# A change to a kernel

A Trainium2 kernel in raw Bass for eight cores. Each change is traced through the code before it is run; then its result is given, and at the end why.

## The inputs

The reference program's inputs, by name, type and shape, before any split over the cores:

~~~text
L0_attn_hidden_states: float32 [4, 512, 512]
L0_attn_Wq: float32 [512, 512]
L0_attn_Wkv: float32 [512, 32]
L0_attn_Wo: float32 [512, 512]
L0_ffn_route_w: float32 [8, 512]
L0_ffn_A: float32 [8, 16, 512]
L0_ffn_Bw: float32 [8, 512, 16]
L1_attn_w_qkv: float32 [1536, 512]
L1_attn_b_qkv: float32 [1536]
L1_attn_w_out: float32 [512, 512]
L1_attn_b_out: float32 [512]
L1_ffn_W_base: float32 [512, 512]
L1_ffn_b_base: float32 [512]
L1_ffn_lora_A: float32 [16, 8, 512]
L1_ffn_lora_B: float32 [16, 512, 8]
L1_ffn_router_W: float32 [16, 512]
L1_ffn_router_b: float32 [16]
L1_ffn_domain_prior: float32 [16]
L1_ffn_active: int32 [4]
~~~

## The kernel

This version passes the check below. Parts that the changes do not touch are left out, as marked.

~~~python
from contextlib import ExitStack
import numpy as np
import concourse.bass as bass
from concourse import mybir
F32 = mybir.dt.float32
F32R = mybir.dt.float32r
BF16 = mybir.dt.bfloat16
I32 = mybir.dt.int32
ALU = mybir.AluOpType
ACT = mybir.ActivationFunctionType
AX = mybir.AxisListType
CORES = 8
P = 128
BATCH, SEQ, D = 4, 512, 512
SHARERS = CORES // BATCH
KC = D // P
QT = SEQ // P
OWN = P // SHARERS
OWN_SEQ = SEQ // SHARERS
OT = OWN_SEQ // P
HEADS, HD = 32, 16
E0, R0 = 8, 16
E1, A1, R1 = 16, 4, 8
Z1 = A1 * R1
EPS = 1e-5
MASKED = -1e30
SCORE_SCALE = HD ** -0.5
RSQRT_MAGIC = 1597463007.0
SIGN_BIT = -2.0 ** 31
UH = 4
UNITS = HEADS // UH
CH = P // HD
CHUNKS = HEADS // CH
STACKS = 3
# ... lines 35 to 37 left out
KV_COLS = V0 + HD
GATED = E0 * R0 + E0
PICKED = Z1 + A1
GROUPS = [(0, 1), (2, 3)]
OWN_GROUPS = [(0,), (1,)]
OTHERS = {"s": "select", "p": "pick", "c": "cut", "k": "project", "n": "rest"}
START_ORDER = "AABsABBAAAcBBpABkB"
MIDDLE_ORDER = "nAABABABBAAABBABABAABABABABBABkB"
LAST_ORDER = "nAABABABABABBAB"
BUSY = {("b_", "T", 0): 6, ("c_", "T", 0): 6, ("c_", "T", 2): 10, ("c_", "z", 0): 8, ("c_", "z", 2): 2,
# ... lines 48 to 50 left out
def merged(steps, groups, order):
    at = {g: iter(steps) for g in "AB"}
    for g in order:
        if g in at:
            yield next(at[g]), groups["AB".index(g)]
        else:
            yield (OTHERS[g], ""), ()
def steps_of(tag, names):
    return [(tag, n) for n in names]
class Attention:
    def __init__(self, tag, own_k, width, groups, half, pieces, views, done_with, first):
        self.first = first
        self.tag, self.own_k, self.width, self.half = tag, own_k, width, half
        self.queries = width * QT
        self.rows = self.queries // P
# ... lines 66 to 76 left out
        self.at = {item: i for i, item in enumerate(order)}
        self.max_at = {item: i for i, item in enumerate(x for x in order if x[0] == "A")}
    def keys(self, g):
        qt = self.groups[g][0]
        return (qt + 1) * P * (QT // self.rows)
# ... lines 82 to 86 left out
ATT1 = Attention(
    "h_", True, OWN,
    [(0, (0, 1)), (0, (2, 3))] + [(1, (j,)) for j in range(UH)], 4,
    [(kt, (0, 1, 2, 3)) for kt in range(QT)],
    (2, 2, 4, 4), (1, 2, 3, 4), 7)
def macaron(nc, w, out):
    ctx = ExitStack()
    def sb(name, shape, dt=F32, c=ctx):
        return c.enter_context(nc.sbuf_tensor(name, shape, dt))
    def ps(name, shape, dt=F32):
        return ctx.enter_context(nc.psum_tensor(name, shape, dt))
    def sem(name):
        return ctx.enter_context(nc.semaphore(name))
    def sems(tag, names):
        return {n: sem(tag + n) for n in names.split()}
    def split(name, shape, c=ctx):
        return sb(name + "_high", shape, F32R, c), sb(name + "_low", shape, F32R, c)
    def dram(name, shape):
        return nc.dram_tensor(name, shape, F32, kind="Internal").ap()
    with ctx:
# ... lines 107 to 133 left out
        def shared(first, then):
            made = []
            sizes = [sum(4 * int(np.prod(s[1:])) for _, s, _ in each) for each in (first, then)]
            with ExitStack() as c:
                made.append([sb(n, s, t, c) for n, s, t in first])
            with ExitStack() as c:
                made.append([sb(n, s, t, c) for n, s, t in then])
            sb(first[0][0] + "_place", [P, max(sizes) // 4])
            return made
        def pair(name, shape):
            return [(name + "_high", shape, F32R), (name + "_low", shape, F32R)]
# ... lines 145 to 147 left out
        (q_parts0,), (q_parts1, k_parts1) = shared([("q_parts0", [P, 4, SEQ], F32R)],
                                                   [("q_parts1", [P, 4, OWN_SEQ], F32R), ("k_parts1", [P, 4, SEQ], F32R)])
        (xhat,), (oT, den) = shared([("xhat", [P, QT, D], F32)], [("oT", [P, 2, SEQ], F32), ("den", [P, 2, SEQ], F32)])
        (xT, wh, whT), probs = shared([("xT", [P, KC, SEQ], F32), ("wh", [P, QT, E0 * R0], F32), ("whT", [P, QT, P], F32)],
                                      [("probs0", [P, UH, SEQ], F32), ("probs1", [P, UH, SEQ - P], F32)])
        (k_all, kv_first, vv0), (vv1,) = shared(
            [("k_all", [P, SEQ], F32R), ("kv_first", [KV_COLS, SEQ], F32R), ("vv0", [P, QT, HD, 2], F32)],
            [("vv1", [P, QT, HEADS, HD, 2], F32)])
        (q0, kv0, o0), kv1 = shared([("w_q0", full, F32), ("w_kv0", [P, KC, KV_COLS], F32), ("w_o0", full, F32)],
                                    pair("w_v1", full) + pair("w_k1", full))
        w_v1, w_k1 = kv1[0:2], kv1[2:4]
        half_w = [P, KC, D // 2]
        first, then = shared(
            pair("w_q0", full) + pair("w_kv0", [P, KC, KV_COLS])
            + [(f"Qs0_{i}", [P, UH, SEQ], F32R) for i in range(STACKS)] + pair("w_o0", full)
            + [("staged", half_w, F32)] + pair("cut", half_w),
            pair("w_base", full) + [("gap", [P, D + P], F32)]
            + [(f"Qs1_{i}", [P, UH, OWN_SEQ], F32R) for i in range(STACKS)]
            + [(f"Ks1_{i}", [P, UH, SEQ], F32R) for i in range(STACKS)] + pair("w_q1", full))
        w_q0, w_kv0, Qs0, w_o0, staged, cut = first[0:2], first[2:4], first[4:7], first[7:9], first[9], first[10:12]
        w_base, Qs1, Ks1, w_q1 = then[0:2], then[3:6], then[6:9], then[9:11]
        w_o1 = w_v1
        act_i, act_f, act_n = sb("act_i", [P, A1], I32), sb("act_f", [P, A1]), sb("act_n", [P, A1])
        row_i, row_f = sb("row_i", [P, 2], I32), sb("row_f", [P, 2])
        rank_i, rank_f = sb("rank_i", [P, R1], I32), sb("rank_f", [P, R1])
        iota_i, part_i, part_f = sb("iota_i", [P, E0], I32), sb("part_i", [P, 1], I32), sb("part_f", [P, 1])
        sel_e, sel_r, sel_er = sb("sel_e", [P, A1]), sb("sel_r", [P, R1]), sb("sel_er", [P, A1, R1])
        sel_e16 = sb("sel_e16", [E1, A1])
        (lora_a, lora_b), (o_raw,) = shared([("lora_a", [P, D], F32), ("lora_b", [P, D], F32)], [("o_raw", [P, 2, SEQ], F32)])
        (rout,), (wzT,) = shared([("rout", [E1, D], F32)], [("wzT", [Z1 + 1, QT, P], F32)])
        rb, prior, lprior = sb("rb", [E1, 1]), sb("prior", [E1, 1]), sb("lprior", [E1, 1])
        bias_bc, ones16 = sb("bias_bc", [E1, P]), sb("ones16", [E1, P])
        Y = [ps(f"Y{t}", [P, 512]) for t in range(QT)]
        pS = [ps(f"S{i}", [P, 2, 512]) for i in range(2)]
        Z = [pS[t // 2][:, t % 2, :] for t in range(QT)]
        turning, pO = Y[0:3], Y[3]
        spread_q = {"m_": dram("spread_q0", (CHUNKS, 2 + 2 * HD, CH, SEQ)),
                    "h_": dram("spread_q1", (CHUNKS, 2 + 2 * HD, CH, OWN_SEQ))}
        spread_k = dram("spread_k", (CHUNKS, 2 * HD, CH, SEQ))
        inv_dram = {"m_": dram("inv0", (CHUNKS, CH, SEQ)), "h_": dram("inv1", (CHUNKS, CH, OWN_SEQ))}
        cut_dram = {n: dram(n + "_cut", (2, P, KC, D)) for n in ("w_q1", "w_o1")}
        got_x = [sem(f"got_x{t}") for t in range(QT)]
        got_raw0 = [sem("got_" + n) for n in ("wkv0", "wq0", "wo0")]
        got_ffn0, got_key_rows, got_pos, got_rows, got_raw1, got_bias = (
            sem(n) for n in ("got_ffn0", "got_key_rows", "got_pos", "got_rows", "got_raw1", "got_bias"))
        iotas, made_masks, zeroed, rounded, keys_in = (
            sem(n) for n in ("iotas", "made_masks", "zeroed", "rounded", "keys_in"))
        high0, low0, masks, s_pick, prior_log, picked, pick_read, pick_low = (
            sem(n) for n in ("high0", "low0", "masks", "s_pick", "prior_log", "picked", "pick_read", "pick_low"))
        got_staged, split1, cut_stored = sem("got_staged"), sem("split1"), sem("cut_stored")
        cut_in = {n: sem(n + "_in") for n in cut_dram}
        zeroed1, keys1_in, ones_in, own_in, stored = (
            sem(n) for n in ("zeroed1", "keys1_in", "ones_in", "own_in", "stored"))
        ln_names = "s_ln xhat xt_ready xt_high "
        F = {"a_": sems("ab_", ln_names + "up_done s_gate wh_done wt_ready wt_done y_ready x_done"),
             "c_": sems("cd_", ln_names + "xt_low z_ready s_gate s_mix lg_done ex_done wz_done wt_ready wt_done y_ready x_done"),
             "p_": sems("pq_", ln_names + "xt_low v_ready v_done")}
        F.update({"b_": F["a_"], "d_": F["c_"], "q_": F["p_"]})
        def nth(tag, t):
            return t + 1 + (QT if tag in ("b_", "d_", "q_") else 0)
        AT = {}
        for at in (ATT0, ATT1):
            s = sems(at.tag, "proj hi_done lo_done ready bank_read s_split max_split rows_out max_in s_ready exp_done pv_done o_done "
                             "gathered inverted inv_out inv_in norm_done s_norm out_done x_done " + ("s_bias" if at.own_k else "kv_in v_in v_ready v_read"))
            s["spread_out"] = [sem(f"{at.tag}spread_out{i}") for i in range(2)]
            s["loaded"] = [sem(f"{at.tag}loaded{i}") for i in range(STACKS)]
            s["packed"] = [sem(f"{at.tag}packed{i}") for i in range(2)]
            AT[at.tag] = s
        HEAD0 = [("Q", 0), ("K", 0)] + [("Q", c) for c in range(1, CHUNKS)]
        HEAD1 = [(kind, c) for c in range(CHUNKS) for kind in "KQ"]
        BANKS0 = [Z[0], Z[3], Z[1], Z[2], Y[3]]
        BANKS1 = [Z[0], Z[2], Z[1], Z[3], Y[3]]
        START = steps_of("a_", FFN0) + steps_of("p_", ("ln", "T"))
        MIDDLE = [("m_", "out")] + steps_of("b_", FFN0) + steps_of("c_", FFN1) + steps_of("q_", ("ln", "T", "V"))
        LAST = [("h_", "out")] + steps_of("d_", FFN1)
        TURNS = len(turning)
        EARLY_KEYS = (0, 2)
        EARLY = 2
        def tile_of(t):
            return slice(t * P, (t + 1) * P)
        def x_of(tag):
            return x_own if tag == "d_" else x
        def head_items(at):
            return HEAD1 if at.own_k else HEAD0
        def head_bank(at, i):
            return (BANKS1 if at.own_k else BANKS0)[i % len(BANKS0)]
        def part(at, kind, c, i):
            return chunk_parts(at, kind, c)[:, i, :]
        def chunk_parts(at, kind, c):
            parts = q_parts0 if not at.own_k else q_parts1 if kind == "Q" else k_parts1
            return parts[:, 2 * (c % 2):2 * (c % 2) + 2, :]
        def scores_view(at, i):
            kt, heads = at.pieces[i]
            buf, each, wide = pS[i % 2], at.views[kt], at.queries - kt * at.width
            if len(heads) == each:
                return buf[:, 0, 0:each * wide].rearrange("p (j w) -> p j w", w=wide)
            if each == 1:
                return buf[:, :, 0:wide]
            return buf[:, :, 0:each * wide].rearrange("p i (j w) -> p i j w", w=wide)
        def probs_of(at, kt, heads):
            view = probs[kt % 2][:, heads[0]:heads[-1] + 1, 0:at.queries - kt * at.width]
            each = at.views[kt]
            return view if each in (1, len(heads)) else view.rearrange("p (i j) w -> p i j w", j=each)
        def item_read(eng, at, item):
            s = AT[at.tag]
            if item[0] == "M":
                eng.wait_ge(s["rows_out"], item[1] + 1)
            else:
                eng.wait_ge(s["bank_read"], at.max_at[item] + 1)
        def stack_loaded(eng, at, n):
            loads = 4 if at.own_k else 2
            eng.wait_ge(AT[at.tag]["loaded"][n % STACKS], (n // STACKS + 1) * loads * 16)
        def store_parts(eng, at, i, kind, c):
            eng.wait_ge(AT[at.tag]["lo_done"], i + 1)
            dst = spread_q[at.tag][c, 2:, :, :] if kind == "Q" else spread_k[c]
            eng.dma_start(dst.rearrange("(i d) h t -> (d h) i t", i=2), chunk_parts(at, kind, c).bitcast(F32)
                          ).then_inc(AT[at.tag]["spread_out"][c % 2], 16)
        def queries(at, n):
            return (Qs1 if at.own_k else Qs0)[n % STACKS]
        def keys(at, n, j, rows, cols):
            return Ks1[n % STACKS][0:rows, j, cols] if at.own_k else k_all[0:rows, cols]
        with nc.Block() as block:
            @block.tensor
            def _(pe):
                def products(dst, factors, start=True, stop=True):
                    for i, (a, b) in enumerate(factors):
                        last = pe.matmul(dst, a, b, start=start and i == 0, stop=stop and i == len(factors) - 1)
                    return last
                def thrice(a, b, chunks=range(KC)):
                    found = []
                    for k in chunks:
                        (ah, al_), (bh, bl) = a(k), b(k)
                        found += [(ah, bh), (ah, bl), (al_, bh)]
                    return found
                def act_cols(cols):
                    return lambda k: (act_high[:, k, cols], act_low[:, k, cols])
                def keep_busy(count):
                    for _ in range(count):
                        pe.matmul(Z[3].rearrange("p (k q) -> p k q", q=P), identb[:],
                                  identb[:].unsqueeze(1).broadcast_to([P, 512 // P, P]), start=True, stop=True)
                def turn_rows(tag, t):
                    s = F[tag]
                    keep_busy(BUSY.get((tag, "T", t), 0))
                    pe.wait_ge(s["xhat"], nth(tag, t))
                    for k in range(KC):
                        last = pe.transpose(Y[t][:, k * P:(k + 1) * P], xhat[:, t, k * P:(k + 1) * P], ident[:])
                    last.then_inc(s["xt_ready"], 1)
                def up(tag, t):
                    s = F[tag]
                    if tag == "a_" and t == 0:
                        pe.wait_ge(got_ffn0, 32)
                    pe.wait_ge(s["xt_high"], nth(tag, t))
                    products(Y[t][:, 0:GATED], [(xT[:, k, tile_of(t)], w_ar0[:, k, :]) for k in range(KC)]
                             ).then_inc(s["up_done"], 1)
                def turn_gated(tag, t):
                    s = F[tag]
                    pe.wait_ge(s["wh_done"], nth(tag, t))
                    pe.transpose(Y[t][:, 0:P], wh[:, t, :], ident[:]).then_inc(s["wt_ready"], 1)
                def down(tag, t):
                    s = F[tag]
                    pe.wait_ge(s["wt_done"], nth(tag, t))
                    pe.matmul(Y[t][:], whT[:, t, :], w_b0[:], start=True, stop=True).then_inc(s["y_ready"], 1)
                def low_rank(tag, t):
                    s = F[tag]
                    keep_busy(BUSY.get((tag, "z", t), 0))
                    if tag == "c_" and t == 0:
                        pe.wait_ge(pick_low, 1)
                        pe.wait_ge(pick_read, 3)
                    pe.wait_ge(s["xt_high"], nth(tag, t))
                    pe.wait_ge(s["xt_low"], nth(tag, t))
                    products(Z[t][:, 0:PICKED], thrice(act_cols(tile_of(t)), lambda k: (w_z1[0][:, k, :], w_z1[1][:, k, :]))
                             ).then_inc(s["z_ready"], 1)
                def base(tag, t):
                    if tag == "c_" and t == 0:
                        pe.wait_ge(split1, SPLIT_AT["w_base"])
                    products(Y[t][:], thrice(act_cols(tile_of(t)), lambda k: (w_base[0][:, k, :], w_base[1][:, k, :])), stop=False)
                def turn_mixed(tag, t):
                    s = F[tag]
                    pe.wait_ge(s["wz_done"], nth(tag, t))
                    pe.transpose(Z[t][0:Z1, 0:P], wz[:, t, :], ident[:]).then_inc(s["wt_ready"], 1)
                def experts(tag, t):
                    s = F[tag]
                    pe.wait_ge(s["wt_done"], nth(tag, t))
                    pe.matmul(Y[t][:], wzT[:, t, :], w_b1[:], start=False, stop=True).then_inc(s["y_ready"], 1)
                def values_of_tile(tag, t):
                    s = F[tag]
                    if t == 0:
                        pe.wait_ge(split1, SPLIT_AT["w_v1"])
                    pe.wait_ge(s["xt_high"], nth(tag, t))
                    pe.wait_ge(s["xt_low"], nth(tag, t))
                    products(Y[t][:], thrice(act_cols(tile_of(t)), lambda k: (w_v1[0][:, k, :], w_v1[1][:, k, :]))
                             ).then_inc(s["v_ready"], 1)
                def output(at, t, chunks):
                    s, weights = AT[at.tag], w_o1 if at.own_k else w_o0
                    pe.wait_ge(s["norm_done"], chunks[-1] + 1 + (t if chunks[-1] == CHUNKS - 1 else 0))
                    if chunks[0] == 0:
                        if t == QT - 1:
                            pe.wait_ge(s["o_done"], UNITS)
                        if t == 0:
                            for item in at.items[-TURNS:]:
                                item_read(pe, at, item)
                            if at.own_k:
                                pe.wait_ge(cut_in["w_o1"], 2 * KC * 16)
                            else:
                                pe.wait_ge(high0, 3)
                                pe.wait_ge(low0, 3)
                    last = products(Y[t][:], thrice(act_cols(tile_of(t)), lambda k: (weights[0][:, k, :], weights[1][:, k, :]), chunks),
                                    start=chunks[0] == 0, stop=chunks[-1] == CHUNKS - 1)
                    if chunks[-1] == CHUNKS - 1:
                        last.then_inc(s["out_done"], 1)
                run = {"T": turn_rows, "up": up, "down": down, "z": low_rank, "base": base, "experts": experts, "V": values_of_tile}
                def step(tag, name, tiles):
                    for t in tiles:
                        if name == "turn":
                            (turn_gated if tag in ("a_", "b_") else turn_mixed)(tag, t)
                        elif name == "out":
                            output(ATT0 if tag == "m_" else ATT1, t, range(CHUNKS - 1, CHUNKS))
                        elif name in run:
                            run[name](tag, t)
                def project(at, i, kind, c, tokens=slice(0, SEQ)):
                    s = AT[at.tag]
                    cols = slice(c * P, (c + 1) * P)
                    if not at.own_k:
                        weights = w_kv0 if kind == "K" else w_q0
                        cols = slice(0, KV_COLS) if kind == "K" else cols
                    else:
                        weights = w_k1 if kind == "K" else w_q1
                    if at.own_k and kind == "Q":
                        moving = lambda k: tuple(a[:, k, :].rearrange("p (t q) -> p t q", q=P)[:, :, 0:OWN] for a in (act_high, act_low))
                        tokens = slice(0, at.queries)
# ... lines 378 to 385 left out
                def max_scores(at, n, lo, hi):
                    s = AT[at.tag]
                    for g in range(lo, hi):
# ... lines 389 to 393 left out
                        qt, heads = at.groups[g]
                        wide, mask = at.keys(g), causal_own if at.own_k else causal
                        masked = SHARERS * P if at.own_k else P
                        view = turning[at.at[item] % 3][:, 0:len(heads) * wide].rearrange("p (h k) -> p h k", k=wide)
                        for i, j in enumerate(heads):
# ... lines 399 to 403 left out
                def max_rows(at, n):
                    s, item = AT[at.tag], ("M", n)
                    pe.wait_ge(s["max_split"], n + 1)
                    item_read(pe, at, at.items[at.at[item] - 3])
                    for qt in range(at.rows):
                        last = pe.transpose(turning[at.at[item] % 3][0:2 * UH, tile_of(qt)],
                                            nm_parts[:, qt].rearrange("p i h -> p (i h)").bitcast(F32), ident[:])
                    last.then_inc(s["ready"], 1)
                def scores(at, n, i):
# ... lines 413 to 418 left out
                    each, wide = at.views[kt], at.queries - kt * at.width
                    together = 1 if at.own_k else each
                    for a in range(0, len(heads), each):
                        bank = pS[i % 2][:, a // each, 0:each * wide].rearrange("p (j w) -> p j w", w=wide)
# ... lines 423 to 430 left out
                def values(at, n, kt):
                    s, NP = AT[at.tag], len(at.pieces)
                    pe.wait_ge(s["exp_done"], n * NP + at.done_with[kt])
                    if kt == 0 and n > 0:
                        pe.wait_ge(s["o_done"], n)
                    for j in range(UH):
                        v = (vv1[:, kt, n * UH + j] if at.own_k else vv0[:, kt]).rearrange("p d s -> p (d s)")
                        last = pe.matmul(pO[32 * j:32 * (j + 1), kt * at.width:at.queries], v,
                                         probs[kt % 2][:, j, 0:at.queries - kt * at.width],
                                         start=kt == 0, stop=kt == QT - 1)
                    last.then_inc(s["pv_done"], 1)
                def gather(at, n):
                    s, r = AT[at.tag], (n % 2) * UH * HD
                    pe.wait_ge(s["o_done"], n + 1)
                    for i, bank in enumerate(Z[0:2]):
                        last = pe.matmul(bank[r:r + UH * HD, 0:at.queries], ident[:, i:P:2], o_raw[:, n % 2, 0:at.queries],
                                         start=True, stop=True)
                    last.then_inc(s["gathered"], 1)
                def units(at):
                    G, NP, s = len(at.groups), len(at.pieces), AT[at.tag]
                    mid = (at.half + G + 1) // 2
                    max_scores(at, 0, TURNS if at.own_k else 0, G)
                    max_rows(at, 0)
                    max_scores(at, 1, 0, at.half)
# ... lines 455 to 498 left out
                def pick_active():
                    pe.wait_ge(s_pick, PICKS)
                    for k in range(KC):
                        pe.matmul(Z[0][:, k * PICKED:k * PICKED + Z1], lora_a[:, k * P:(k + 1) * P],
                                  sel_er[:].rearrange("p a r -> p (a r)"), start=k == 0, stop=True, skip_group_check=True)
                        last = pe.matmul(Z[0][:, k * PICKED + Z1:(k + 1) * PICKED], rout[:, k * P:(k + 1) * P], sel_e16[:],
                                         start=False, stop=True, skip_group_check=True)
                    last.then_inc(picked, 1)
                    pe.matmul(Z[1][0:Z1, :], sel_er[:].rearrange("p a r -> p (a r)"), lora_b[:], start=True, stop=True).then_inc(picked, 1)
                    pe.matmul(Z[2][:, 0:A1], bias_bc[:], sel_e16[:], start=True, stop=True).then_inc(picked, 1)
# ... lines 509 to 545 left out
                for (tag, name), tiles in merged(MIDDLE, GROUPS, MIDDLE_ORDER):
                    step(tag, name, tiles)
                    if tag == "project":
# ... lines 549 to 551 left out
                        for i in EARLY_KEYS:
                            project(ATT1, i, *HEAD1[i], first_half)
                s = AT["h_"]
                pe.wait_ge(split1, SPLIT_AT["w_k1"])
                pe.wait_ge(cut_in["w_q1"], 32)
# ... lines 557 to 569 left out
            def _(act):
                def take_rows(tag, t):
                    s = F[tag]
                    act.wait_ge(s["xt_ready"], nth(tag, t))
                    act.copy((xT if tag in ("a_", "b_") else act_high)[:, :, tile_of(t)],
                             Y[t][:].rearrange("p (k q) -> p k q", k=KC)).then_inc(s["xt_high"], 1)
                def take_turned(tag, t):
                    s = F[tag]
                    act.wait_ge(s["wt_ready"], nth(tag, t))
                    if tag in ("a_", "b_"):
                        act.copy(whT[:, t, :], Y[t][:, 0:P]).then_inc(s["wt_done"], 1)
                    else:
                        act.copy(wzT[0:Z1, t, :], Z[t][0:Z1, 0:P]).then_inc(s["wt_done"], 1)
                def take_values(tag, t):
                    s = F[tag]
                    act.wait_ge(s["v_ready"], t + 1)
                    act.copy(vv1[:, t, :, :, 0], Y[t][:].rearrange("p (h d) -> p h d", h=HEADS)).then_inc(s["v_done"], 1)
                def exp_logits(tag, t):
                    s = F[tag]
                    act.wait_ge(s["lg_done"], nth(tag, t))
                    act.activation(ex[:, t, :], lg[:, t, :], ACT.Exp, bias=nm[:, t:t + 1],
                                   accum_out=sm[:, t:t + 1]).then_inc(s["ex_done"], 1)
                run = {"V": take_values, "T": take_rows, "turn": take_turned, "z": exp_logits}
                def step(tag, name, tiles):
                    for t in tiles:
                        if name in run:
                            run[name](tag, t)
                def high(at, i, kind, c):
                    s = AT[at.tag]
                    act.wait_ge(s["proj"], i + 1)
                    if not at.own_k and kind == "K":
                        act.copy(kv_first[0:3 * HD, :], head_bank(at, i)[0:3 * HD, :]).then_inc(s["hi_done"], 1)
                        act.copy(kv_first[V0:KV_COLS, :].bitcast(F32), head_bank(at, i)[V0:KV_COLS, :]).then_inc(s["v_in"], 1)
                        return
                    if c >= 2:
                        act.wait_ge(s["spread_out"][c % 2], (2 if at.own_k else 1) * 16)
                    src = head_bank(at, i)[:, 0:at.queries if kind == "Q" else SEQ]
                    if at.own_k:
                        col = c + (CHUNKS if kind == "K" else 0)
                        act.activation(part(at, kind, c, 0), src, ACT.Identity, bias=b_qk1[:, col:col + 1]).then_inc(s["hi_done"], 1)
                    else:
                        act.copy(part(at, kind, c, 0), src).then_inc(s["hi_done"], 1)
                def copy_max(at, n):
                    s = AT[at.tag]
                    if n > 0:
                        act.wait_ge(s["max_in"], n * 16)
                    act.wait_ge(s["ready"], at.at[("M", n)] + 1)
                    act.copy(nm_rows[:, 0:at.queries], turning[at.at[("M", n)] % 3][0:2 * UH, 0:at.queries]).then_inc(s["rows_out"], 1)
                def exps(at, n, i):
                    s, NP = AT[at.tag], len(at.pieces)
                    kt, heads = at.pieces[i]
                    if n * QT + kt >= 2:
                        act.wait_ge(s["pv_done"], n * QT + kt - 1)
                    act.wait_ge(s["s_ready"], n * NP + i + 1)
                    act.activation(probs_of(at, kt, heads), scores_view(at, i), ACT.Exp, scale=SCORE_SCALE).then_inc(s["exp_done"], 1)
# ... lines 625 to 666 left out
            def _(dve):
                V_SCALE = (1024.0 / 27.0) ** 2
                LN = 9
                def norm(tag, tiles):
                    s, G = F[tag], len(tiles)
                    base = (nth(tag, tiles[0]) - 1) * LN
                    def each(i, op):
                        for j, t in enumerate(tiles):
                            if i:
                                dve.wait_ge(s["s_ln"], base + (i - 1) * G + j + 1)
                            op(t, ln_ve[:, t:t + 1], ln_y[:, t:t + 1], ln_a[:, t:t + 1]).then_inc(s["s_ln"], 1)
                    def statistics(t, v, y, a):
                        if tag == "a_":
                            dve.wait_ge(got_x[t], 16)
                        elif tag in ("b_", "d_"):
                            dve.wait_ge(AT["m_" if tag == "b_" else "h_"]["x_done"], t + 1)
                        else:
                            before = {"p_": "a_", "c_": "b_", "q_": "c_"}[tag]
                            dve.wait_ge(F[before]["x_done"], nth(before, t))
                        return dve.bn_stats(stats[:, t, :], x_of(tag)[:, t, :])
# ... lines 687 to 700 left out
                def low_rows(tag, tiles):
                    if tag in ("a_", "b_"):
                        return
                    s = F[tag]
                    for t in tiles:
                        dve.wait_ge(s["xt_high"], nth(tag, t))
                        dve.tensor_tensor(act_low[:, :, tile_of(t)], Y[t][:].rearrange("p (k q) -> p k q", k=KC),
                                          act_high[:, :, tile_of(t)].bitcast(F32), ALU.subtract).then_inc(s["xt_low"], 1)
# ... lines 709 to 711 left out
                    def each(i, op):
                        for j, t in enumerate(tiles):
                            if i:
                                dve.wait_ge(s["s_gate"], base + (i - 1) * G + j + 1)
                            else:
                                dve.wait_ge(s["up_done"], nth(tag, t))
                            op(t, Y[t][:, E0 * R0:GATED], mx[:, t:t + 1], pick[:, t:t + 1]).then_inc(s["s_gate" if i < 4 else "wh_done"], 1)
# ... lines 719 to 725 left out
                def add_half(tag, tiles):
                    s = F[tag]
                    for t in tiles:
                        xt = x_of(tag)[:, t, :]
                        dve.wait_ge(s["y_ready"], nth(tag, t))
                        dve.scalar_tensor_tensor(xt, Y[t][:], 0.5, xt, ALU.mult, ALU.add).then_inc(s["x_done"], 1)
                def logits(tag, tiles):
                    s = F[tag]
                    for t in tiles:
                        dve.wait_ge(s["z_ready"], nth(tag, t))
                        dve.tensor_tensor(lg[:, t, :], Z[t][:, Z1:PICKED], gate_b[:], ALU.add).then_inc(s["s_gate"], 1)
                    for t in tiles:
                        dve.wait_ge(s["s_gate"], nth(tag, t))
                        dve.tensor_reduce(nm[:, t:t + 1], lg[:, t, :], AX.X, ALU.max, negate=True).then_inc(s["lg_done"], 1)
# ... lines 740 to 753 left out
                def add_output(tag, tiles):
                    s = AT[tag]
                    for t in tiles:
                        xt = (x_own if tag == "h_" else x)[:, t, :]
                        dve.wait_ge(s["out_done"], t + 1)
                        if tag == "h_":
                            dve.wait_ge(s["s_bias"], t + 1)
                        dve.tensor_tensor(xt, Y[t][:], xt, ALU.add).then_inc(s["x_done"], 1)
# ... lines 762 to 764 left out
                def low(at, i, kind, c):
                    s = AT[at.tag]
                    dve.wait_ge(s["hi_done"], i + 1)
                    if not at.own_k and kind == "K":
                        rows = kv_first[2 * HD:3 * HD, :]
                        dve.tensor_tensor(rows, head_bank(at, i)[2 * HD:3 * HD, :], rows.bitcast(F32), ALU.subtract).then_inc(s["lo_done"], 1)
                        return
                    src, h = head_bank(at, i)[:, 0:at.queries if kind == "Q" else SEQ], part(at, kind, c, 0).bitcast(F32)
                    if at.own_k:
                        col = c + (CHUNKS if kind == "K" else 0)
                        dve.scalar_tensor_tensor(part(at, kind, c, 1), src, b_qk1[:, col:col + 1], h, ALU.add, ALU.subtract
# ... lines 776 to 778 left out
                def maxima(at, n, lo, hi):
                    s = AT[at.tag]
                    for g in range(lo, hi):
                        item = ("A", n, g)
                        dve.wait_ge(s["ready"], at.at[item] + 1)
                        if g == 0 and n > 0:
                            dve.wait_ge(s["max_split"], n)
                        qt, heads = at.groups[g]
                        m, wide = len(heads), at.keys(g)
                        dve.tensor_reduce(neg_max[:, qt, heads[0]:heads[0] + m],
                                          turning[at.at[item] % 3][:, 0:m * wide].rearrange("p (h k) -> p h k", h=m),
                                          AX.X, ALU.max, negate=True).then_inc(s["bank_read"], 1)
                def split_max(at, n):
                    s = AT[at.tag]
                    h, l = nm_parts[:, 0:at.rows, 0, :], nm_parts[:, 0:at.rows, 1, :]
                    item_read(dve, at, ("A", n, len(at.groups) - 1))
                    if n > 0:
                        dve.wait_ge(s["ready"], at.at[("M", n - 1)] + 1)
                    dve.tensor_copy(h, neg_max[:, 0:at.rows, :]).then_inc(s["s_split"], 1)
                    dve.wait_ge(s["s_split"], n + 1)
                    dve.tensor_tensor(l, neg_max[:, 0:at.rows, :], h.bitcast(F32), ALU.subtract).then_inc(s["max_split"], 1)
                def normalise_rest(at):
                    for t in range(at.rows // 2, at.rows):
                        normalise_last(at, t)
                def invert_sums(at, c):
                    s = AT[at.tag]
                    for i in range(2):
                        dve.wait_ge(s["packed"][i], (c + 1) * 32)
                    view = sums[:, c % 2, 0:at.queries // HD]
                    dve.reciprocal(view, view).then_inc(s["inverted"], 1)
                def normalise(at, c, src, cols, inverses, k):
# ... lines 810 to 812 left out
                    dve.wait_ge(s["s_norm"], k + 1)
                    if at.own_k:
                        dve.tensor_scalar(h, o, b_v1[:, c:c + 1], None, ALU.add).then_inc(s["s_norm"], 1)
                        dve.wait_ge(s["s_norm"], k + 2)
# ... lines 817 to 821 left out
                def normalise_chunk(at, c):
                    dve.wait_ge(AT[at.tag]["inv_in"], (c + 1) * 16)
                    cols = slice(0, at.queries)
                    normalise(at, c, oT[:, c % 2, cols], cols, 0, 2 * c)
                def normalise_last(at, t):
                    s, c, k, cols = AT[at.tag], CHUNKS - 1, 2 * (CHUNKS - 1) + 3 * t, tile_of(t)
                    dve.wait_ge(s["gathered"], 2)
                    dve.reciprocal(den[:, 1, cols], Z[1][:, cols]).then_inc(s["s_norm"], 1)
                    dve.wait_ge(s["s_norm"], k + 1)
                    normalise(at, c, Z[0][:, cols], cols, 1, k + 1)
                def units(at):
# ... lines 833 to 838 left out
                    for n in range(UNITS):
# ... lines 840 to 844 left out
                        if n % 2 == 1 and n >= 3:
                            normalise_chunk(at, (n - 3) // 2)
                        if at.own_k and 2 <= n < 2 + OT:
                            if n == 2:
                                dve.wait_ge(own_in, QT * 16)
# ... lines 850 to 857 left out
                    def one(ins):
                        nonlocal k
                        ins.then_inc(s_pick, 1)
                        k += 1
                        dve.wait_ge(s_pick, k)
# ... lines 863 to 870 left out
                    one(dve.tensor_scalar(row_i[:, 1:2], part_i[:], R1 - 1, None, ALU.bitwise_and))
                    one(dve.tensor_copy(row_f[:], row_i[:]))
                    one(dve.tensor_copy(part_f[:], part_i[:]))
                    one(dve.tensor_copy(rank_f[:], rank_i[:]))
                    one(dve.tensor_scalar(sel_e[:], act_f[:], row_f[:, 0:1], None, ALU.is_equal))
                    one(dve.tensor_scalar(sel_r[:], rank_f[:], row_f[:, 1:2], None, ALU.is_equal))
                    one(dve.tensor_tensor(sel_er[:], sel_e[:].unsqueeze(2).broadcast_to([P, A1, R1]),
                                          sel_r[:].unsqueeze(1).broadcast_to([P, A1, R1]), ALU.mult))
                    one(dve.tensor_scalar(sel_e16[:], act_f[0:E1, :], part_f[0:E1, :], None, ALU.is_equal))
                    dve.wait_ge(prior_log, 1)
                    one(dve.tensor_tensor(rb[:], rb[:], lprior[:], ALU.add))
                    one(dve.tensor_scalar(bias_bc[:], ones16[:], rb[:, 0:1], None, ALU.mult))
                    assert k == PICKS
                def low_picked():
                    dve.wait_ge(pick_read, 1)
                    dve.tensor_tensor(w_z1[1][:].rearrange("p k m -> p (k m)"), Z[0][:, 0:KC * PICKED],
                                      w_z1[0][:].rearrange("p k m -> p (k m)").bitcast(F32), ALU.subtract).then_inc(pick_low, 1)
                dve.wait_ge(iotas, 3)
                dve.tensor_scalar(number8[:], iota_i[:], float(-E0), None, ALU.add).then_inc(masks, 1)
                dve.wait_ge(masks, 1)
                for (tag, name), tiles in merged(START, GROUPS, START_ORDER):
                    run.get(name, nothing)(tag, tiles)
                    if tag == "select":
                        picks()
                    if tag == "pick":
                        low_picked()
                dve.wait_ge(got_pos, 2 * 16)
                dve.tensor_scalar(causal[:], pos_row[:, 0:P], pos_col[:, 0:1], MASKED, ALU.is_gt, ALU.mult).then_inc(masks, 1)
                dve.tensor_scalar(causal_t[:], pos_row[:, 0:P], pos_col[:, 0:1], MASKED, ALU.is_lt, ALU.mult).then_inc(masks, 1)
                dve.tensor_scalar(causal_own[:], pos_row[:], pos_col[:, 1:2], MASKED, ALU.is_gt, ALU.mult).then_inc(masks, 1)
                s = AT["m_"]
                for i in range(ATT0.first):
                    if i == 2:
                        dve.wait_ge(s["v_ready"], 1)
                        dve.tensor_copy(vv0[:, :, :, 0], Z[3][:, 0:QT * HD].rearrange("p (t d) -> p t d", t=QT)).then_inc(s["v_read"], 1)
                    low(ATT0, i, *HEAD0[i])
                units(ATT0)
                for (tag, name), tiles in merged(MIDDLE, GROUPS, MIDDLE_ORDER):
                    if tag == "rest":
                        normalise_rest(ATT0)
                    run.get(name, nothing)(tag, tiles)
                for i in range(ATT1.first):
                    low(ATT1, i, *HEAD1[i])
                units(ATT1)
                for (tag, name), tiles in merged(LAST, OWN_GROUPS, LAST_ORDER):
                    if tag == "rest":
                        normalise_rest(ATT1)
                    run.get(name, nothing)(tag, tiles)
            @block.gpsimd
            def _(pool):
                places = {"w_v1": w_v1, "w_k1": w_k1, "w_base": w_base}
                def half_cols(i):
                    return slice(HALVES[i][1] * (D // 2), (HALVES[i][1] + 1) * (D // 2))
                def load_half(i):
                    pool.dma_start(staged[:], w[HALVES[i][0]].rearrange("(c p) m -> p c m", p=P)[:, :, half_cols(i)]).then_inc(got_staged, 16)
                def split_half(i):
                    name, cols = HALVES[i][0], half_cols(i)
                    cuts = sum(n not in places for n, _ in HALVES[:i])
                    if name in places:
                        h, l = (p[:, :, cols] for p in places[name])
                    else:
                        h, l = cut[0][:], cut[1][:]
                        if cuts:
                            pool.wait_ge(cut_stored, cuts * 32)
                    if name == "w_base":
                        pool.wait_ge(AT["m_"]["proj"], len(HEAD0))
                    pool.wait_ge(got_staged, (i + 1) * 16)
                    pool.tensor_copy(h, staged[:]).then_inc(split1, 1)
                    pool.wait_ge(split1, 2 * i + 1)
                    pool.tensor_tensor(l, staged[:], h.bitcast(F32), ALU.subtract).then_inc(split1, 1)
                    pool.wait_ge(split1, 2 * i + 2)
                    if i + 1 < len(HALVES):
                        load_half(i + 1)
                    if name not in places:
                        for p in range(2):
                            pool.dma_start(cut_dram[name][p, :, :, cols], cut[p][:].bitcast(F32)).then_inc(cut_stored, 16)
                pool.memset(ident[:], 0.0).then_inc(zeroed, 1)
                pool.memset(identb[:], 0.0).then_inc(zeroed, 1)
                pool.iota(part_i[:], [[0, 1]], base=0, channel_multiplier=1).then_inc(iotas, 1)
                pool.iota(rank_i[:], [[1, R1]], base=0, channel_multiplier=0).then_inc(iotas, 1)
                pool.iota(iota_i[:], [[1, E0]], base=0, channel_multiplier=0).then_inc(iotas, 1)
                pool.wait_ge(zeroed, 2)
                for m in (ident, identb):
                    pool.affine_select(out=m[:], in_=m[:], compare_op=ALU.not_equal, fill=1.0, base=0,
                                       pattern=[[-1, P]], channel_multiplier=1).then_inc(made_masks, 1)
                pool.memset(ones16[:], 1.0).then_inc(made_masks, 1)
                for m in [k_all] + list(Qs0):
                    pool.memset(m[:].bitcast(F32), 0.0).then_inc(zeroed, 1)
                pool.memset(vv0[:, :, :, 1], 1.0).then_inc(ones_in, 1)
                load_half(0)
                pool.wait_ge(got_key_rows, 16)
                pool.tensor_copy(key_rows_r[:], key_rows[:]).then_inc(rounded, 1)
                split_half(0)
                for i, (m, (h, l)) in enumerate(((kv0, w_kv0), (q0, w_q0))):
                    pool.wait_ge(high0, i + 1)
                    pool.tensor_tensor(l[:], m[:], h[:].bitcast(F32), ALU.subtract).then_inc(low0, 1)
                pool.wait_ge(got_raw0[2], 16)
                pool.tensor_copy(w_o0[0][:], o0[:]).then_inc(high0, 1)
                pool.wait_ge(high0, 3)
                pool.tensor_tensor(w_o0[1][:], o0[:], w_o0[0][:].bitcast(F32), ALU.subtract).then_inc(low0, 1)
                pool.wait_ge(low0, 3)
                for i in range(1, len(HALVES)):
                    split_half(i)
                pool.wait_ge(AT["m_"]["out_done"], QT)
                for m in Ks1 + Qs1:
                    pool.memset(m[:].bitcast(F32), 0.0).then_inc(zeroed1, 1)
                for t in range(QT):
                    pool.memset(vv1[:, t, :, :, 1], 1.0).then_inc(ones_in, 1)
                for i, (kind, c) in enumerate(HEAD1):
                    if kind == "K" and c >= 2:
                        pool.wait_ge(AT["h_"]["loaded"][c - 1], 4 * 16)
                    store_parts(pool, ATT1, i, kind, c)
            @block.sync
            def _(sp):
                def chunks(name):
                    return w[name].rearrange("(c p) m -> p c m", p=P)
                def load_stack(at, n):
                    s, c, h = AT[at.tag], n // 2, (n % 2) * UH
                    sp.wait_ge(s["spread_out"][c % 2], (2 if at.own_k else 1) * (c // 2 + 1) * 16)
                    if n >= STACKS:
                        sp.wait_ge(s["s_ready"], (n - STACKS + 1) * len(at.pieces))
                    def load(stack, src, row, lo, hi):
                        sp.dma_start(stack[n % STACKS][row:row + hi - lo, :, :].bitcast(F32),
                                     src[c, lo:hi, h:h + UH, :]).then_inc(s["loaded"][n % STACKS], 16)
                    Q = Qs1 if at.own_k else Qs0
                    load(Q, spread_q[at.tag], 0, 0, 2 + 2 * HD)
                    load(Q, spread_q[at.tag], 2 + 2 * HD, 2, 2 + HD)
                    if at.own_k:
                        load(Ks1, spread_k, PART0, 0, HD)
                        load(Ks1, spread_k, PART0 + HD, 0, 2 * HD)
                def load_max(at, n):
                    s = AT[at.tag]
                    sp.wait_ge(s["rows_out"], n + 1)
                    sp.dma_start(queries(at, n)[MAX0:P, :, :].bitcast(F32), nm_rows[:, 0:at.queries].bitcast(F32)
                                 ).then_inc(s["max_in"], 16)
                def pack(at, n):
                    s, c, r = AT[at.tag], n // 2, (n % 2) * UH * HD
                    rows = slice(r, r + UH * HD)
                    if n % 2 == 0 and c >= 2:
                        sp.wait_ge(s["norm_done"], c - 1)
                        sp.wait_ge(s["inv_out"], (c - 1) * 16)
                    sp.wait_ge(s["o_done"], n + 1)
                    sp.dma_start(sums[rows, c % 2, 0:at.queries // HD], o_raw[1:P:2 * HD, n % 2, 0:at.queries]
                                 ).then_inc(s["packed"][n % 2], 16)
                    sp.dma_start(oT[rows, c % 2, 0:at.queries], o_raw[0:P:2, n % 2, 0:at.queries]).then_inc(s["packed"][n % 2], 16)
                def store_inverses(at, c):
                    s = AT[at.tag]
                    sp.wait_ge(s["inverted"], c + 1)
                    sp.dma_start(inv_dram[at.tag][c].rearrange("h (d q) -> (h d) q", d=HD), sums[:, c % 2, 0:at.queries // HD]
                                 ).then_inc(s["inv_out"], 16)
                def load_inverses(at, c):
                    s = AT[at.tag]
                    sp.wait_ge(s["inv_out"], (c + 1) * 16)
                    if c:
                        sp.wait_ge(s["norm_done"], c)
                    sp.dma_start(den[:, 0, 0:at.queries], inv_dram[at.tag][c].unsqueeze(1).broadcast_to([CH, HD, at.queries])
                                 ).then_inc(s["inv_in"], 16)
                def units(at):
                    load_max(at, 0)
                    for n in range(UNITS):
                        if n + 1 < UNITS:
                            load_max(at, n + 1)
                        if at.own_k and 1 <= n <= KC:
                            if n == 1:
                                sp.wait_ge(F["q_"]["v_done"], QT)
                            for p in range(2):
                                sp.dma_start(w_o1[p][:, n - 1, :].bitcast(F32), cut_dram["w_o1"][p, :, n - 1, :]
                                             ).then_inc(cut_in["w_o1"], 16)
                        if n % 2 == 0 and n >= 2:
                            store_inverses(at, n // 2 - 1)
                        if n + STACKS < UNITS:
                            load_stack(at, n + STACKS)
                        if n % 2 == 0 and n >= 2:
                            load_inverses(at, n // 2 - 1)
                        if n // 2 < CHUNKS - 1:
                            pack(at, n)
                for t in range(QT):
                    sp.dma_start(x[:, t, :], w["x"][t * P:(t + 1) * P, :]).then_inc(got_x[t], 16)
                sp.dma_start(w_ar0[:], chunks("ar0")).then_inc(got_ffn0, 16)
                sp.dma_start(w_b0[:], w["b0"]).then_inc(got_ffn0, 16)
                sp.dma_start(act_i[:], w["active"].partition_broadcast(P)).then_inc(got_raw1, 16)
                sp.dma_start(lora_a[:], w["lora_a"]).then_inc(got_raw1, 16)
                sp.dma_start(lora_b[:], w["lora_b"]).then_inc(got_raw1, 16)
                sp.dma_start(rout[:], w["router_w"]).then_inc(got_raw1, 16)
                sp.dma_start(rb[:], w["router_b"].rearrange("(e a) -> e a", a=1)).then_inc(got_raw1, 16)
                sp.dma_start(prior[:], w["prior"].rearrange("(e a) -> e a", a=1)).then_inc(got_raw1, 16)
                sp.dma_start(w_b1[Z1:Z1 + 1, :], w["b_base"].rearrange("(a d) -> a d", a=1)).then_inc(got_raw1, 16)
                sp.dma_start(kv0[:], chunks("wkv0")).then_inc(got_raw0[0], 16)
                sp.dma_start(q0[:], chunks("wq0")).then_inc(got_raw0[1], 16)
                sp.dma_start(key_rows[:], w["key_rows"]).then_inc(got_key_rows, 16)
                for tag in spread_q:
                    sp.dma_start(spread_q[tag][:, 0:2, :, :], w["slopes"][:, :, :, 0:spread_q[tag].shape[3]]
                                 ).then_inc(got_rows, 16)
                sp.dma_start(pos_row[:], w["pos_row"].partition_broadcast(P)).then_inc(got_pos, 16)
                sp.dma_start(pos_col[:], w["pos_col"]).then_inc(got_pos, 16)
                sp.dma_start(o0[:], chunks("wo0")).then_inc(got_raw0[2], 16)
                sp.dma_start(b_qk1[:], w["bqk1"]).then_inc(got_bias, 16)
                sp.dma_start(b_v1[:], w["bv1"]).then_inc(got_bias, 16)
                sp.dma_start(b_o1[:], w["bo1"].partition_broadcast(P)).then_inc(got_bias, 16)
                sp.wait_ge(rounded, 1)
                sp.wait_ge(zeroed, 3 + STACKS)
                for row, at in ((0, 0), (2, MAX0)):
                    sp.dma_start(k_all[at:at + 2, :].bitcast(F32), key_rows_r[row:row + 2, :].bitcast(F32)).then_inc(keys_in, 16)
                s = AT["m_"]
                sp.wait_ge(got_rows, 2 * 16)
                for i, (kind, c) in enumerate(HEAD0):
                    if kind == "K":
                        sp.wait_ge(s["lo_done"], i + 1)
                        sp.dma_start(k_all[PART0:PART0 + 3 * HD, :].bitcast(F32), kv_first[0:3 * HD, :].bitcast(F32)).then_inc(s["kv_in"], 16)
                        load_stack(ATT0, 0)
                        load_stack(ATT0, 1)
                    else:
                        store_parts(sp, ATT0, i, kind, c)
                        if c == 1:
                            load_stack(ATT0, 2)
                units(ATT0)
                sp.wait_ge(s["out_done"], QT)
                sp.wait_ge(cut_stored, len(cut_dram) * 2 * 32)
                sp.wait_ge(split1, 2 * len(HALVES))
                for p in range(2):
                    sp.dma_start(w_q1[p][:].bitcast(F32), cut_dram["w_q1"][p]).then_inc(cut_in["w_q1"], 16)
                sp.wait_ge(zeroed1, 2 * STACKS)
                for m in Ks1:
                    for row, at in ((0, 0), (2, MAX0)):
                        for j in range(UH):
                            sp.dma_start(m[at:at + 2, j, :].bitcast(F32), key_rows_r[row:row + 2, :].bitcast(F32)).then_inc(keys1_in, 16)
                for t in range(QT):
                    sp.wait_ge(F["c_"]["x_done"], t + 1)
                    sp.dma_start(x_own[(t % SHARERS) * OWN:(t % SHARERS + 1) * OWN, t // SHARERS, :], x[0:OWN, t, :]).then_inc(own_in, 16)
                for n in range(STACKS):
                    load_stack(ATT1, n)
                units(ATT1)
                for t in range(OT):
                    sp.wait_ge(F["d_"]["x_done"], nth("d_", t))
                    sp.dma_start(out[t], x_own[:, t, :]).then_inc(stored, 16)
                sp.wait_ge(stored, OT * 16)
HALVES = [("w_q1", 0), ("w_v1", 0), ("w_q1", 1), ("w_v1", 1), ("w_o1", 0), ("w_k1", 0), ("w_o1", 1), ("w_k1", 1),
          ("w_base", 0), ("w_base", 1)]
SPLIT_AT = {name: 2 * (HALVES.index((name, 1)) + 1) for name, _ in HALVES}
PICKS = 16
def kernel(**inputs):
# ... lines 1112 to 1114 left out
    def by_dim(m):
        return m.reshape(*m.shape[:-1], CHUNKS, CH, HD).swapaxes(-1, -2).reshape(m.shape)
# ... lines 1117 to 1160 left out
    aps = {n: nc.dram_tensor(f"in_{n}", a.shape, mybir.dt.from_np(a.dtype), kind="ExternalInput").ap()
           for n, a in arrays[0].items()}
    out = nc.dram_tensor("out_x", (OT, P, D), F32, kind="ExternalOutput").ap()
# ... lines 1164 to 1168 left out
~~~

## The check

Each version is built for the chip and then run in the instruction-level simulator with its race detector on. The run must end, and the outputs must be finite and agree with the reference within bounds. A version can fail by a data race, a semaphore race, a deadlock, NaN or inf, wrong values, a read of memory that it has not written, or a refusal by the build. The simulator fills memory that was never written with NaN and refuses most reads of bytes that still belong to an earlier tile.

## Change 1, to the kernel above

~~~diff
--- before.py
+++ after.py
@@ -255,7 +255,7 @@
             else:
                 eng.wait_ge(s["bank_read"], at.max_at[item] + 1)
         def stack_loaded(eng, at, n):
-            loads = 4 if at.own_k else 2
+            loads = 5 if at.own_k else 3
             eng.wait_ge(AT[at.tag]["loaded"][n % STACKS], (n // STACKS + 1) * loads * 16)
         def store_parts(eng, at, i, kind, c):
             eng.wait_ge(AT[at.tag]["lo_done"], i + 1)
@@ -978,7 +978,7 @@
                     pool.memset(vv1[:, t, :, :, 1], 1.0).then_inc(ones_in, 1)
                 for i, (kind, c) in enumerate(HEAD1):
                     if kind == "K" and c >= 2:
-                        pool.wait_ge(AT["h_"]["loaded"][c - 1], 4 * 16)
+                        pool.wait_ge(AT["h_"]["loaded"][c - 1], 5 * 16)
                     store_parts(pool, ATT1, i, kind, c)
             @block.sync
             def _(sp):
@@ -993,7 +993,8 @@
                         sp.dma_start(stack[n % STACKS][row:row + hi - lo, :, :].bitcast(F32),
                                      src[c, lo:hi, h:h + UH, :]).then_inc(s["loaded"][n % STACKS], 16)
                     Q = Qs1 if at.own_k else Qs0
-                    load(Q, spread_q[at.tag], 0, 0, 2 + 2 * HD)
+                    load(Q, spread_q[at.tag], 2, 2, 2 + 2 * HD)
+                    load(Q, spread_q[at.tag], 0, 0, 2)
                     load(Q, spread_q[at.tag], 2 + 2 * HD, 2, 2 + HD)
                     if at.own_k:
                         load(Ks1, spread_k, PART0, 0, HD)
~~~

### Trace

1. The hunks, in order.
 - `stack_loaded`: `loads` goes from 4 to 5 for `own_k`, and from 2 to 3 otherwise. It affects waits on `loaded[0..2]` of `m_` and `h_`.
 - Pool, `HEAD1` loop: the wait on `AT["h_"]["loaded"][c - 1]` goes from 64 to 80.
 - SP, `load_stack`: the Q load of rows 0:34 becomes two loads, rows 2:34 and rows 0:2. Each increments `loaded[n % STACKS]`. Buffers are `Qs0`/`Qs1` and DRAM `spread_q`.

2. Shapes and coverage. HD = 16, so `2 + 2 * HD` = 34. `load(..., 2, 2, 34)` writes stack rows 2:2+32 = 2:34 from `src[c, 2:34, h:h+4, :]`. `load(..., 0, 0, 2)` writes rows 0:2 from `src[c, 0:2, ...]`. The unchanged `load(..., 34, 2, 18)` writes 34:50. Destination rows 0:34 receive the same source rows as before, with no gap or overlap. For `h_`, the width is 256 on both sides; for `m_`, it is 512. Every source index stays below 34, the extent of `spread_q`.
 Is a DMA starting at partition 2 legal? The 32-partition steps of the Trainium skill concern matmul tile positions. Here dim 0 steps partitions and later dims stay within a row, as the DMA page requires. Dtypes are equal after `.bitcast(F32)`, so HWDGE has no cast. Closed.

3. Increments per `load_stack`. ATT0: three Q loads, 48. ATT1: three Q loads plus `load(Ks1, spread_k, PART0, 0, HD)` and `load(Ks1, spread_k, PART0 + HD, 0, 2 * HD)`, five loads, 80. `stack_loaded` asks (n // 3 + 1) * 48 or * 80. Unit 0: 48/80 on `loaded[0]`. Unit 4: 96/160 on `loaded[1]`. Unit 7: 144/240 on `loaded[1]`, whose loads are n = 1, 4, 7. All totals are exact. `load_max` uses `max_in` and the key rows use `keys1_in`, so nothing printed adds to `loaded`. The value 240 is below the 384 that `keys1_in` reaches by its own 24 DMAs.

4. Can two groups of loads on one semaphore blend? The DMA page of the Trainium skill warns that increments of two DMAs in flight can fill a count, and that only the full count proves landing. Within a group the wait is for the whole group. Between groups, load n = 3 waits `s_ready` >= 1 * len(pieces), meaning all unit 0 scores are complete. Those scores use stack 0, so PE has to have passed its wait of 48 or 80 first. Load n = 7 waits `s_ready` >= 5 * pieces, behind unit 4 on stack 1. The PE call site of `stack_loaded` lies in omitted lines of `max_scores`; the shared helper carries the new count to its caller.

5. Overwrites of a stack. The new 0:2 DMA comes after the same `s_ready` wait as the other loads, so rows 0:2 of stack n % 3 are rewritten only after unit n - 3 has been read. For the first three loads of `m_`, `sp.wait_ge(zeroed, 3 + STACKS)` = 6 covers two identity memsets, `k_all` and three `Qs0`. For `h_`, `sp.wait_ge(zeroed1, 2 * STACKS)` = 6 covers `Ks1` and `Qs1`. `load_max` touches `MAX0:P`, the same rows as before relative to 0:50. No new overlap appears.

6. Who writes the DRAM source of the new small load? `spread_q[tag][:, 0:2]` is filled from `w["slopes"]`, and `sp.wait_ge(got_rows, 2 * 16)` precedes the `HEAD0` loop and all loads. Rows 2: come from `store_parts`; `sp.wait_ge(s["spread_out"][c % 2], ...)` sits before all the loads. `m_` n = 0 needs 16 on `spread_out[0]`; n = 2 needs 16 on `spread_out[1]`; `h_` n = 6 (c = 3) needs 64 on `spread_out[1]`. All are full counts.

7. Could pool's 80 deadlock? At K, c = 2 it waits `loaded[1]` >= 80. `load_stack(ATT1, 1)` needs `spread_out[0]` >= 32, from K0 and Q0, stored earlier. Five DMAs give exactly 80. At c = 3 it waits `loaded[2]` >= 80; load n = 2 needs `spread_out[1]` >= 32, from K1 and Q1, also earlier. Could n = 4 or 5 add to these first? n = 4 needs `spread_out[0]` >= 64, which requires pool's c = 2 stores, after its wait on `loaded[1]`. n = 5 needs unit 2's scores, which follow PE's wait of 80 on `loaded[2]`. The 80 is met by the first group alone. Leaving 64 would have been ambiguous; it was updated.

8. Engine spread: an outer dim of 34 gives k = 2, while 32 gives 16; the two-row load has k = 2. Each still posts 16 in total, so only timing changes. Descriptor counts are far below 65,535.

9. Weighing. No fault was found. The riskiest new access is the separate write of `Qs` rows 0:2, closed by the counts 3 and 5 in `stack_loaded` and by the `s_ready` wait in `load_stack`. The residual risk is a literal wait on `loaded` in omitted lines. The forecast is that the version passes.

Verdict before the run: it passes the check (chance of passing: 94 in 100).

### Result

The version passed the check. It also gave the right result on a Trainium2 chip.

## Why change 1 passed

A near version failed with a semaphore race:

~~~text
SemaphoreRace: Pool (I-4031) waits for semaphore $226 h_loaded1 >= 64, which can be met by SP (I-4213) (incremented it to 16), SP (I-4214) (incremented it to 32), SP (I-4215) (incremented it to 48), SP (I-4216) (incremented it to 64) and also by SP (I-4214) (incremented it to 32), SP (I-4215) (incremented it to 48), SP (I-4216) (incremented it to 64), SP (I-4217) (incremented it to 80): on hardware the wait may pass after either.
~~~

From that version to this one:

~~~diff
--- before.py
+++ after.py
@@ -979,5 +979,5 @@
                 for i, (kind, c) in enumerate(HEAD1):
                     if kind == "K" and c >= 2:
-                        pool.wait_ge(AT["h_"]["loaded"][c - 1], 4 * 16)
+                        pool.wait_ge(AT["h_"]["loaded"][c - 1], 5 * 16)
                     store_parts(pool, ATT1, i, kind, c)
             @block.sync
~~~

Splitting the Q load raises each `load_stack(ATT1, n)` from four DMAs to five, three into `Qs1` and two into `Ks1`, so `loaded[n % STACKS]` gains 80 per group. The easiest place to break is the one printed wait on `loaded` that does not go through `stack_loaded`: Pool's literal count before it stores K chunks 2 and 3. The line that keeps it right is `pool.wait_ge(AT["h_"]["loaded"][c - 1], 5 * 16)`.

The near version differs only there, with `4 * 16`. Its message shows SP I-4213 to I-4216 reaching 64, and I-4214 to I-4217, also four increments of 16, meeting the wait without I-4213. Any four of five DMAs can therefore satisfy the wait, because issue order is not completion order. I-4217 is likely the last `Ks1` load of the group, which reads `spread_k`. Pool's next K store goes to another chunk, `spread_k[c]`, and the message reports no data race, so the reported fault is the ambiguous count. The rule comes from the message and from the DMA page: only the full count shows that all the data landed. With 80, all five are required, and a later group on `loaded[1]` cannot add early, since load 4 needs `spread_out[0]` at 64, which Pool's own c = 2 K store helps to reach.

The trace in hindsight. The forecast was right. Step 7 decided it: it found five DMAs giving 80, excluded loads 4 and 5 from meeting the count early, and named 64 as ambiguous, which the near run confirms. Steps 3 and 4 recount correctly: 48 and 80 per group, 96/160 for unit 4, 144/240 for unit 7, and 24 key-row DMAs giving 384. Step 4 rested on the left-out call site of `stack_loaded`, and step 9 kept a doubt about another literal wait on `loaded` in left-out lines; the simulator pass settles that doubt for the checker, and the chip run gave the right result.

To carry over. When one DMA is split in two on a counted semaphore, recount every wait on that semaphore, literal waits on other engines included, and check that a later group cannot supply the missing increments.
